# A change to a kernel

A Trainium2 kernel in Tile. Each change is traced through the code before it is run; then its result is given, and at the end why.

## The inputs

The reference program's inputs, by name, type and shape:

~~~text
x: float32 [8, 48, 48, 192]
L0_conv_in_proj_w: float32 [768, 192]
L0_conv_conv_w: float32 [384, 1, 3, 3]
L0_conv_conv_b: float32 [384]
L0_conv_x_proj_w: float32 [4, 44, 384]
L0_conv_dt_w: float32 [4, 384, 12]
L0_conv_dt_bias: float32 [4, 384]
L0_conv_A_logs: float32 [1536, 16]
L0_conv_Ds: float32 [1536]
L0_conv_ln_w: float32 [384]
L0_conv_ln_b: float32 [384]
L0_conv_out_proj_w: float32 [192, 384]
L1_conv_in_proj_w: float32 [4, 768, 192]
L1_conv_conv_w: float32 [4, 384, 1, 3]
L1_conv_conv_b: float32 [4, 384]
L1_conv_x_proj_w: float32 [4, 44, 384]
L1_conv_dt_proj_w: float32 [4, 384, 12]
L1_conv_dt_proj_b: float32 [4, 384]
L1_conv_A_log: float32 [4, 384, 16]
L1_conv_D_skip: float32 [4, 384]
L1_conv_out_proj_w: float32 [4, 192, 384]
~~~

## The kernel

This version passes the check below.

~~~python
from contextlib import ExitStack
import numpy as np
import concourse.bass as bass
import concourse.tile as tile
from concourse import mybir
from concourse.masks import make_identity
from concourse._compat import with_exitstack
F32 = mybir.dt.float32
AF = mybir.ActivationFunctionType
ALU = mybir.AluOpType
PSUM = bass.MemoryType.PSUM
DRAM = bass.MemoryType.DRAM
NIMG = 8
S = 48
L = S * S
C = 192
CP = 96
NM = 2
DI = 384
P = 128
NJ = 3
N = 16
R = 12
E = R + 2 * N
RT = 8
T = RT * S
NC = L // T
TB = T // P
NS = 2
NSEG = N * NJ
MID = (10, 26)
GROUP = 6
DIRECT = ((5, 11), (5, 11))
EVERY = (99, 6)
def mirrored(ap):
    (pstep, pnum), (step, num) = ap.ap
    return bass.AP(ap.tensor, ap.offset + (num - 1) * step, [(pstep, pnum), (-step, num)])
def rows(ap):
    return ap.rearrange("p (a b) -> p a b", b=S)
class Common:
    def __init__(self, ctx, tc):
        self.tc, self.nc = tc, tc.nc
        nc = self.nc
        self.const = ctx.enter_context(tc.tile_pool(name="const", bufs=1))
        self.ps_y = ctx.enter_context(tc.tile_pool(name="ps_y", bufs=1, space=PSUM))
        self.ps_b = ctx.enter_context(tc.tile_pool(name="ps_b", bufs=3, space=PSUM))
        self.ps_w = ctx.enter_context(tc.tile_pool(name="ps_w", bufs=1, space=PSUM))
        self.dram = ctx.enter_context(tc.tile_pool(name="dram", bufs=1, space=DRAM))
        self.bcd = ctx.enter_context(tc.tile_pool(name="bcd", bufs=3, space=DRAM))
        self.later = []
        self.free = [0, 1]
        self.ident = self.const.tile([P, P], F32, name="ident")
        make_identity(nc, self.ident)
        self.gmat = self.const.tile([CP, CP], F32, name="gmat")
        nc.gpsimd.memset(self.gmat, 1.0 / GROUP)
        g3 = self.gmat.rearrange("p (g c) -> p g c", c=GROUP)
        ng = CP // GROUP
        nc.gpsimd.affine_select(
            out=g3, in_=g3, compare_op=ALU.is_ge, fill=0.0,
            base=0, pattern=[[-GROUP, ng], [0, GROUP]], channel_multiplier=1,
        )
        nc.gpsimd.affine_select(
            out=g3, in_=g3, compare_op=ALU.is_ge, fill=0.0,
            base=GROUP - 1, pattern=[[GROUP, ng], [0, GROUP]], channel_multiplier=-1,
        )
    def tables(self):
        self.nc.scalar.preload_act_table_set("natural_log_exp_and_others")
    def bank(self, name):
        while not self.free:
            yield None
        k = self.free.pop(0)
        return self.ps_w.tile([P, 512], F32, tag=f"wk{k}", name=name), k
    def give(self, k):
        self.free.append(k)
    def negative_exp(self, a):
        self.nc.scalar.activation(a, a, AF.Exp)
        self.nc.vector.tensor_scalar(a, a, -1.0, None, ALU.mult)
    def diagonals(self, out, w):
        for i in range(w.shape[1]):
            self.nc.vector.tensor_scalar(out[:, i, :], self.ident, w[:, i : i + 1], None, ALU.mult)
    def group_norm(self, pool, st, scale, shift, eps):
        nc = self.nc
        mv = pool.tile([CP, NM, 2], F32, tag="gn_mv", name="gn_mv", bufs=2)
        for m in range(NM):
            nc.vector.bn_aggr(mv[:, m, :], st[:, m].rearrange("p c s -> p (c s)"))
        mean = pool.tile([CP, NM], F32, tag="gn_mean", name="gn_mean", bufs=2)
        ps, k = yield from self.bank("gn_ps")
        nc.tensor.matmul(ps[:CP, :NM], self.gmat, mv[:, :, 0], start=True, stop=True)
        yield 1, 2
        nc.vector.tensor_copy(mean, ps[:CP, :NM])
        d = pool.tile([CP, NM], F32, tag="gn_d", name="gn_d", bufs=2)
        nc.vector.tensor_tensor(d, mv[:, :, 0], mean, ALU.subtract)
        nc.vector.tensor_tensor(d, d, d, ALU.mult)
        nc.vector.tensor_tensor(d, d, mv[:, :, 1], ALU.add)
        yield 0, 2
        nc.tensor.matmul(ps[:CP, 2 * NM : 3 * NM], self.gmat, d, start=True, stop=True)
        yield 1, 2
        nc.vector.tensor_scalar(scale, ps[:CP, 2 * NM : 3 * NM], eps, None, ALU.add)
        self.give(k)
        nc.scalar.activation(scale, scale, AF.Sqrt)
        self.tables()
        yield 0, 2
        nc.vector.reciprocal(scale, scale)
        nc.vector.scalar_tensor_tensor(shift, mean, -1.0, scale, ALU.mult, ALU.mult)
        yield 0, 1
    def project(self, pool, pair):
        nc = self.nc
        dts = []
        bc = self.bcd.tile([2, N, T], F32, tag="bc", name="bc")
        bt = pool.tile([P, 2, TB, E], F32, tag="bt", name="bt", bufs=2)
        for i, item in enumerate(pair):
            wts = item["wts"]
            ps, k = yield from self.bank("xd_ps")
            psv = rows(ps[:E, :T])
            for j in range(NJ):
                nc.tensor.matmul(
                    psv, wts["xp"][:, j, :], item["u"](j), start=(j == 0), stop=(j == NJ - 1)
                )
                yield 1, j // (NJ - 1)
            xd = pool.tile([E, T], F32, tag="xd", name="xd", bufs=1)
            nc.scalar.copy(xd, ps[:E, :T])
            self.give(k)
            nc.sync.dma_start(bc[i], xd[R + N : E, :])
            yield 0, 2
            ps, k = yield from self.bank("bt_ps")
            for b in range(TB):
                nc.tensor.transpose(
                    ps[:, b * E : (b + 1) * E], xd[:, b * P : (b + 1) * P], self.ident[:E, :E]
                )
            yield 0.5, 1
            nc.scalar.copy(bt[:, i].rearrange("p b e -> p (b e)"), ps[:, : TB * E])
            self.give(k)
            while item["before"] and not item["before"].get("decayed"):
                yield None
            dt = pool.tile([P, NJ, T], F32, tag="dt", name="dt", bufs=3)
            dts.append(dt)
            for j in range(NJ):
                ps, k = yield from self.bank("dt_ps")
                nc.tensor.matmul(
                    ps[:, :T], wts["dtw"][:, j * P : (j + 1) * P], xd[:R, :], start=True, stop=True
                )
                yield 0.7, 1
                nc.vector.tensor_scalar(
                    dt[:, j, :], ps[:, :T], wts["dtb"][:, j : j + 1], None, ALU.add
                )
                self.give(k)
            item.update(bt=bt[:, i], bc=bc[i])
        yield 0, 1
        for item, dt in zip(pair, dts):
            nc.scalar.activation(dt, dt, AF.Softplus)
            item["dt"] = dt
        self.tables()
    def product(self, pool, item, j):
        if j == 0:
            item["du"] = pool.tile([P, NJ, T], F32, tag="du", name="du", bufs=2)
        self.nc.gpsimd.tensor_tensor(
            rows(item["du"][:, j, :]), rows(item["dt"][:, j, :]), item["u"](j), ALU.mult
        )
        item["multiplied"] = j == NJ - 1
    def turned(self, pool, item):
        nc, du = self.nc, item["du"]
        dtu = pool.tile([P, TB, DI], F32, tag="dtu", name="dtu", bufs=2)
        for b in range(TB):
            ps, k = yield from self.bank("du_ps")
            for j in range(NJ):
                nc.tensor.transpose(
                    ps[:, j * P : (j + 1) * P], du[:, j, b * P : (b + 1) * P], self.ident
                )
            yield 0.5, 1
            nc.scalar.copy(dtu[:, b, :], ps[:, :DI])
            self.give(k)
        item["dtu"] = dtu
    def spread(self, pool, bc, n):
        t = pool.tile([P, 2, T], F32, tag="cc", name="cc", bufs=3)
        row = bc[n : n + 2, :]
        src = bass.AP(row.tensor, row.offset, [(0, P), (1, 2 * T)])
        self.nc.sync.dma_start(t.rearrange("p n t -> p (n t)"), src)
        return t
    def stream(self, pool, items, direct, every, begin, decay, scan, finish, rate, held):
        nc = self.nc
        total = len(items) * NSEG
        das, bts, ccs, bps, hs = {}, {}, {}, {}, {}
        work = self.later
        state = dict(credit=0.0)
        def advance(s, until=None):
            state["credit"] = min(state["credit"] + rate, 2 * rate)
            tried = set()
            while "dt" not in until if until else state["credit"] > 0:
                able = [w for w in work if (until or w[1] <= s) and id(w) not in tried]
                if not able:
                    return
                w = min(able, key=lambda w: w[0])
                try:
                    did = next(w[2])
                except StopIteration:
                    work.remove(w)
                    continue
                if did is None:
                    tried.add(id(w))
                    continue
                tried.clear()
                state["credit"] -= did[0]
                w[1] = s + did[1]
        def decays(s):
            i, r = divmod(s, NSEG)
            n, j = divmod(r, NJ)
            item = items[i]
            if s % NS == 0:
                das[s // NS] = decay()
            a, views = das[s // NS]
            dst, src = views(a[:, s % NS, :], item["dt"][:, j, :])
            nc.scalar.activation(dst, src, AF.Exp, scale=item["A"][:, j, n : n + 1])
            item["decayed"] = r == NSEG - 1
        def fetch(s):
            i, r = divmod(s, NSEG)
            if r % (2 * NJ) == 0:
                ccs[i, r // (2 * NJ)] = self.spread(pool, items[i]["bc"], r // NJ)
        tiles = [(n, b) for n in range(N) if n not in direct for b in range(TB)]
        def weigh(s):
            i, r = divmod(s, NSEG)
            item = items[i]
            p, r = divmod(r, 2 * NJ)
            todo = [(n, b) for n in (2 * p, 2 * p + 1) if n not in direct for b in range(TB)]
            if r >= len(todo):
                return
            n, b = todo[r]
            if b == 0:
                bts[i, n] = pool.tile([P, TB, DI], F32, tag="bT", name="bT", bufs=3)
            to, of, by = bts[i, n][:, b, :], item["dtu"][:, b, :], item["bt"][:, b, R + n : R + n + 1]
            if tiles.index((n, b)) % every == every - 1:
                nc.gpsimd.tensor_tensor(to, of, by.to_broadcast((P, DI)), ALU.mult)
            else:
                nc.scalar.activation(to, of, AF.Copy, scale=by)
        def place(s):
            i, r = divmod(s, NSEG)
            n, j = divmod(r, NJ)
            item = items[i]
            bps[s] = ps = self.ps_b.tile([P, 512], F32, tag="b", name="b")
            for b in range(TB):
                if n in direct:
                    of = item["bt"][:, b, R + n : R + n + 1].to_broadcast((P, P))
                else:
                    of = bts[i, n][:, b, j * P : (j + 1) * P]
                nc.tensor.transpose(ps[:, b * P : (b + 1) * P], of, self.ident)
        def multiply(s):
            i, r = divmod(s, NSEG)
            n, j = divmod(r, NJ)
            if n in direct:
                b = bps[s][:, :T]
                nc.vector.tensor_tensor(b, b, items[i]["du"][:, j, :], ALU.mult)
        def gather(f):
            i, r = divmod(f * NS, NSEG)
            p, r = divmod(r // NS, NJ)
            cc, h = ccs[i, p], hs[f]
            c = cc if r == 1 else cc[:, r // 2, :].unsqueeze(1).to_broadcast((P, NS, T))
            nc.gpsimd.tensor_tensor(h, h, c, ALU.mult)
        def add(s):
            i, r = divmod(s, NSEG)
            n, j = divmod(r, NJ)
            item = items[i]
            if r == 0:
                item["sum"] = [
                    self.ps_y.tile([P, 512], F32, tag=f"y{b}", name="y") for b in range(TB)
                ]
            h = hs[s // NS]
            for b in range(TB):
                nc.tensor.matmul(
                    item["sum"][b][:, j * P : (j + 1) * P], h[:, s % NS, b * P : (b + 1) * P],
                    self.ident, is_transpose=True, skip_group_check=True,
                    start=(n == 0 and j == 0), stop=(n == N - 1 and j == NJ - 1),
                )
            if s % NS == NS - 1:
                del hs[s // NS]
        def leave(item):
            yt = pool.tile([P, TB, DI], F32, tag="yt", name="yt", bufs=1)
            for b in range(TB):
                nc.scalar.copy(yt[:, b, :], item["sum"][b][:, :DI])
            def y(j):
                ps, k = yield from self.bank("yb_ps")
                for b in range(TB):
                    nc.tensor.transpose(
                        ps[:, b * P : (b + 1) * P], yt[:, b, j * P : (j + 1) * P], self.ident
                    )
                yield 0.5, 1
                return ps[:, :T], k
            item["y"] = y
            return finish(item)
        def prepare(p):
            yield from begin(p)
            yield from self.project(pool, items[2 * p : 2 * p + 2])
        for i, item in enumerate(items):
            item["before"] = items[i - 3] if i >= 3 else None
        DECAY, WEIGH, FETCH, PLACE, ADD = 5, 8, 10, 2, 5
        for _ in prepare(0):
            pass
        for j in range(NJ):
            self.product(pool, items[0], j)
        for _ in self.turned(pool, items[0]):
            pass
        adds = []
        for s in range(-FETCH, total + ADD + 2):
            i, r = divmod(s, NSEG)
            if 0 <= s < total and i + 1 < len(items):
                if r == ADD + 2 and i % 2 == 0 and i + 2 < len(items):
                    work.append([s + NSEG + MID[1] - ADD - 6, s, prepare(i // 2 + 1)])
                at, odd = divmod(r - MID[i % 2], 2)
                if 0 <= at < NJ and not odd:
                    advance(s, items[i + 1])
                    self.product(pool, items[i + 1], at)
                elif at == NJ and not odd:
                    work.append([(i + 1) * NSEG - WEIGH - 1, s, self.turned(pool, items[i + 1])])
            if 0 <= s + FETCH < total:
                fetch(s + FETCH)
            if 0 <= s + WEIGH < total:
                weigh(s + WEIGH)
            if 0 <= s + DECAY < total:
                decays(s + DECAY)
            if 0 <= s + PLACE < total:
                place(s + PLACE)
            if 0 <= s < total:
                if r % NS == 0:
                    hs[s // NS] = pool.tile([P, NS, T], F32, tag="h", name="h", bufs=held)
                multiply(s)
                scan(items[i], r, hs[s // NS], das[s // NS][0], bps.pop(s))
                if r % NS == NS - 1:
                    das.pop(s // NS)
            if s > 0 and s % NS == 0 and s <= total:
                gather(s // NS - 1)
            if s >= 0:
                advance(s)
            if 0 <= s - ADD < total:
                adds.append(s - ADD)
            if i == 0 or not ADD <= r < ADD + 2:
                for at in adds[:2]:
                    add(at)
                del adds[:2]
            if r == ADD - 1 and i > 0:
                work.append([s + NSEG // 2, s + 3, leave(items[i - 1])])
        while work:
            s += 1
            advance(s)
@with_exitstack
def layer0(ctx, cm, x, x2, w, norm):
    tc, nc = cm.tc, cm.nc
    wp = ctx.enter_context(tc.tile_pool(name="l0_w", bufs=1))
    pool = ctx.enter_context(tc.tile_pool(name="l0_p", bufs=2))
    def load(name):
        t = wp.tile(list(w[name].shape), F32, name=f"l0_{name}")
        nc.scalar.dma_start(t, w[name])
        return t
    cw, cb, xp, dtw, dtb = [load(n) for n in ("conv_w", "conv_b", "xp", "dtw", "dtb")]
    A, D, lnw, lnb, wout = [load(n) for n in ("A", "D", "ln_w", "ln_b", "out")]
    cm.negative_exp(A)
    diag = wp.tile([P, NJ * 9, P], F32, name="l0_diag")
    cm.diagonals(diag, cw.rearrange("p j k -> p (j k)"))
    dsum = wp.tile([P, NJ], F32, name="l0_dsum")
    nc.vector.tensor_tensor(dsum, D[:, 0, :], D[:, 1, :], ALU.add)
    nc.vector.tensor_tensor(dsum, dsum, D[:, 2, :], ALU.add)
    nc.vector.tensor_tensor(dsum, dsum, D[:, 3, :], ALU.add)
    ones = wp.tile([P, P], F32, name="l0_ones")
    nc.gpsimd.memset(ones, 1.0 / DI)
    eps = wp.tile([P, 1], F32, name="l0_eps")
    nc.gpsimd.memset(eps, 1e-6)
    pad = wp.tile([P, S + 2, S + 2], F32, name="pad")
    nc.gpsimd.memset(pad, 0.0)
    u = wp.tile([P, NJ, L], F32, name="u")
    acc = wp.tile([P, NJ, L], F32, name="acc")
    carry = wp.tile([P, N * NJ], F32, name="carry")
    win = wp.tile(list(w["in"].shape), F32, name="l0_in")
    zs = [cm.dram.tile([P, NJ, L], F32, name=f"z{b}") for b in range(NIMG)]
    vs = [cm.dram.tile([P, NJ, L], F32, name=f"v{b}") for b in range(NIMG)]
    def piece(b, c):
        xc = pool.tile([CP, NM, T], F32, tag="xc", name="xc", bufs=4)
        nc.sync.dma_start(xc, x[b][:, :, c * T : (c + 1) * T])
        return xc
    stats, done = {}, set()
    def prologue(b):
        gn = pool.tile([CP, 2, NM], F32, tag="gn", name="gn", bufs=2)
        nc.sync.dma_start(win, w["in"])
        st = pool.tile([CP, NM, NC, 6], F32, tag="gn_st", name="gn_st", bufs=1)
        nxt = piece(b, 0)
        for c in range(NC):
            xc, nxt = nxt, piece(b, c + 1) if c + 1 < NC else None
            yield 0, 4
            for m in range(NM):
                nc.vector.bn_stats(st[:, m, c, :], xc[:, m, :])
        yield from cm.group_norm(pool, st, gn[:, 0], gn[:, 1], 1e-5)
        wb = pool.tile([P, 2 * NJ], F32, tag="wb", name="wb", bufs=1)
        ps, k = yield from cm.bank("wb_ps")
        for j in range(2 * NJ):
            for m in range(NM):
                nc.tensor.matmul(
                    ps[:, j : j + 1], win[:, m, j * P : (j + 1) * P], gn[:, 1, m : m + 1],
                    start=(m == 0), stop=(m == NM - 1),
                )
            yield 0.5, j // (2 * NJ - 1)
        nc.vector.tensor_copy(wb, ps[:, : 2 * NJ])
        cm.give(k)
        for m in range(NM):
            nc.scalar.activation(win[:, m, :], win[:, m, :], AF.Copy, scale=gn[:, 0, m : m + 1])
        for j in range(NJ):
            nxt = piece(b, 0)
            yield 0, 8
            for c in range(NC):
                xc, nxt = nxt, piece(b, c + 1) if c + 1 < NC else None
                for i in (j, NJ + j):
                    ps, k = yield from cm.bank("xi_ps")
                    for m in range(NM):
                        nc.tensor.matmul(
                            ps[:, :T], win[:, m, i * P : (i + 1) * P], xc[:, m, :],
                            start=(m == 0), stop=(m == NM - 1),
                        )
                        yield 1, m
                    if i < NJ:
                        nc.vector.tensor_scalar(
                            pad[:, 1 + c * RT : 1 + (c + 1) * RT, 1 : S + 1], rows(ps[:, :T]),
                            wb[:, i : i + 1], None, ALU.add,
                        )
                    else:
                        z = pool.tile([P, T], F32, tag="v", name="zv", bufs=2)
                        nc.scalar.activation(z, ps[:, :T], AF.Identity, bias=wb[:, i : i + 1])
                        nc.sync.dma_start(zs[b][:, j, c * T : (c + 1) * T], z)
                    cm.give(k)
            yield 0, 2
            for c in range(NC):
                ps, k = yield from cm.bank("cv_ps")
                for t in range(9):
                    ky, kx = divmod(t, 3)
                    nc.tensor.matmul(
                        rows(ps[:, :T]), diag[:, j * 9 + t, :],
                        pad[:, c * RT + ky : (c + 1) * RT + ky, kx : kx + S],
                        start=(t == 0), stop=(t == 8),
                    )
                    yield 1, t // 8
                v = pool.tile([P, T], F32, tag="v", name="v", bufs=2)
                nc.scalar.activation(v, ps[:, :T], AF.Identity, bias=cb[:, j : j + 1])
                cm.give(k)
                nc.sync.dma_start(vs[b][:, j, c * T : (c + 1) * T], v)
        done.add(b)
    def enter(b, part):
        q = slice(part * L // 3, (part + 1) * L // 3)
        if part == 0:
            assert b in done
            for i in range(3):
                qi = slice(i * L // 3, (i + 1) * L // 3)
                nc.sync.dma_start(u[:, :, qi], vs[b][:, :, qi])
            yield 0, 8
        nc.scalar.activation(u[:, :, q], u[:, :, q], AF.Silu)
        cm.tables()
        yield 0, 4
    def tail(b, c):
        cs = slice(c * T, (c + 1) * T)
        a = acc[:, :, cs]
        xr = piece(b, c)
        yield 0, 1
        ps, k = yield from cm.bank("mu_ps")
        for j in range(NJ):
            nc.tensor.matmul(ps[:, :T], ones, a[:, j, :], start=(j == 0), stop=(j == NJ - 1))
            yield 1, j // (NJ - 1)
        nc.vector.tensor_tensor(
            a, a, ps[:, :T].unsqueeze(1).to_broadcast((P, NJ, T)), ALU.subtract
        )
        cm.give(k)
        yield 0, 1
        sq = pool.tile([P, NJ, T], F32, tag="z", name="sq", bufs=1)
        nc.scalar.activation(sq, a, AF.Square)
        yield 0, 2
        ps, k = yield from cm.bank("var_ps")
        for j in range(NJ):
            nc.tensor.matmul(ps[:, :T], ones, sq[:, j, :], start=(j == 0), stop=(j == NJ - 1))
            yield 1, j // (NJ - 1)
        rs = sq[:, 0, :]
        nc.scalar.activation(rs, ps[:, :T], AF.Ln, bias=eps)
        cm.give(k)
        nc.scalar.activation(rs, rs, AF.Exp, scale=-0.5)
        yield 0, 2
        nc.vector.tensor_tensor(a, a, rs.unsqueeze(1).to_broadcast((P, NJ, T)), ALU.mult)
        yield 0, 1
        z = pool.tile([P, NJ, T], F32, tag="z", name="z", bufs=1)
        nc.sync.dma_start(z, zs[b][:, :, cs])
        for j in range(NJ):
            nc.scalar.activation(
                a[:, j, :], a[:, j, :], AF.Identity,
                bias=lnb[:, j : j + 1], scale=lnw[:, j : j + 1],
            )
        yield 0, 8
        yield 0, 1
        nc.scalar.activation(z, z, AF.Silu)
        cm.tables()
        yield 0, 2
        for j in range(NJ):
            nc.gpsimd.tensor_tensor(a[:, j, :], a[:, j, :], z[:, j, :], ALU.mult)
            yield 0, 2
        if c == 0:
            stats[b] = pool.tile([CP, NM, NC, 6], F32, tag="x2_st", name="x2_st", bufs=1)
        st = stats[b]
        for m in range(NM):
            ps, k = yield from cm.bank("o_ps")
            for j in range(NJ):
                nc.tensor.matmul(
                    ps[:CP, :T], wout[:, j, m * CP : (m + 1) * CP], a[:, j, :],
                    start=(j == 0), stop=(j == NJ - 1),
                )
                yield 1, j // (NJ - 1)
            nc.vector.tensor_tensor(xr[:, m, :], xr[:, m, :], ps[:CP, :T], ALU.add)
            cm.give(k)
            nc.vector.bn_stats(st[:, m, c, :], xr[:, m, :])
        nc.sync.dma_start(x2[b][:, :, cs], xr)
        if c == NC - 1:
            yield from cm.group_norm(pool, st, norm[:, b, 0], norm[:, b, 1], 1e-5)
        done.add((b, c))
    def seen(t, j, k, c):
        order = "p (h w) -> p h w" if k % 2 == 0 else "p (h w) -> p w h"
        return t[:, j, :].rearrange(order, w=S)[:, c * RT : (c + 1) * RT, :]
    items = []
    for b in range(NIMG):
        for k in range(4):
            rev = k >= 2
            order = range(NC - 1, -1, -1) if rev else range(NC)
            for n, c in enumerate(order):
                items.append(dict(
                    b=b, k=k, c=c, reverse=rev, start=(n == 0), last=(n == NC - 1), A=A[:, k],
                    wts=dict(xp=xp[:, k], dtw=dtw[:, k, :], dtb=dtb[:, k, :]),
                    u=lambda j, k=k, c=c: seen(u, j, k, c),
                ))
    per = 4 * NC
    def begin(p):
        b, i = divmod(2 * p, per)
        if i < NC:
            while p > 0 and not items[2 * p - 1].get("multiplied"):
                yield None
            yield from enter(b, i // 2)
    def decay():
        return pool.tile([P, NS, T], F32, tag="a", name="a", bufs=4), lambda a, dt: (a, dt)
    def scan(item, at, h, a, b):
        order = mirrored if item["reverse"] else (lambda v: v)
        if item["start"] and at == 0:
            nc.gpsimd.memset(carry, 0.0)
        s = at % NS
        nc.vector.tensor_tensor_scan(
            order(h[:, s, :]), order(a[:, s, :]), order(b[:, :T]),
            carry[:, at : at + 1], ALU.mult, ALU.add,
        )
        if s == NS - 1 and not item["last"]:
            nc.gpsimd.tensor_copy(
                carry[:, at + 1 - NS : at + 1], h[:, :, 0 if item["reverse"] else T - 1]
            )
    def finish(item):
        b, k, c, y = item["b"], item["k"], item["c"], item["y"]
        for j in range(NJ):
            yj, bank = yield from y(j)
            yj = rows(yj)
            a = seen(acc, j, k, c)
            if k == 0:
                nc.vector.scalar_tensor_tensor(
                    a, seen(u, j, k, c), dsum[:, j : j + 1], yj, ALU.mult, ALU.add
                )
            else:
                nc.vector.tensor_tensor(a, a, yj, ALU.add)
            cm.give(bank)
    tails = {}
    def closing(item):
        b, k, c = item["b"], item["k"], item["c"]
        if k == 0 and b > 0:
            while (b - 1, c) not in done:
                yield next(tails[b - 1], (0, 0))
        yield from finish(item)
        if k == 3 and item["last"]:
            tails[b] = meanwhile(b)
            cm.later.append([1e9, 0, tails[b]])
    def meanwhile(b):
        for c in range(NC):
            yield from tail(b, c)
        if b + 2 < NIMG:
            yield from prologue(b + 2)
    for _ in prologue(0):
        pass
    if NIMG > 1:
        cm.later.append([1e9, 0, prologue(1)])
    cm.stream(pool, items, DIRECT[0], EVERY[0], begin, decay, scan, closing, 0.55, 5)
@with_exitstack
def layer1_stage(ctx, cm, stage, src, x2, dst, w, norm):
    tc, nc = cm.tc, cm.nc
    wp = ctx.enter_context(tc.tile_pool(name=f"s{stage}_w", bufs=1))
    pool = ctx.enter_context(tc.tile_pool(name=f"s{stage}_p", bufs=2))
    def load(name):
        v = w[name]
        v = v[:, 2 * stage : 2 * stage + 2]
        t = wp.tile(list(v.shape), F32, name=f"s{stage}_{name}")
        nc.scalar.dma_start(t, v)
        return t
    win, cw, cb, xp, dtw, dtb = [load(n) for n in ("in", "conv_w", "conv_b", "xp", "dtw", "dtb")]
    A, D, wout = [load(n) for n in ("A", "D", "out")]
    cm.negative_exp(A)
    K = 3
    das = [wp.tile([P, NS, T], F32, name=f"s{stage}_da{i}") for i in range(6)]
    for da in das:
        nc.gpsimd.memset(da.rearrange("p n (s t) -> p (n s) t", t=S)[:, :, 0], 0.0)
    def lines(xn, m, d):
        r = rows(xn[:, m, :])
        if d == 0:
            return r
        part, seqs, (step, num) = r.ap
        return bass.AP(r.tensor, r.offset + (num - 1) * step, [part, seqs, (-step, num)])
    raws, xns = {}, {}
    def fetch(b):
        raws[b] = wp.tile([CP, NM, L], F32, tag="raw", name="raw")
        nc.sync.dma_start(raws[b], src[b])
    made, gated, finished = set(), set(), set()
    def inputs(p):
        b, c = divmod(p, NC)
        xn = xns[p % 2] = pool.tile([CP, NM, T], F32, tag="xn", name="xn", bufs=2)
        for m in range(NM):
            to = rows(xn[:, m, :])
            of = raws[b][:, m, :].rearrange("p (b a) -> p a b", a=S)[:, c * RT : (c + 1) * RT, :]
            if stage == 0:
                nc.scalar.activation(
                    to, of, AF.Identity,
                    scale=norm[:, b, 0, m : m + 1], bias=norm[:, b, 1, m : m + 1],
                )
            else:
                nc.scalar.copy(to, of)
        if c == NC - 1 and b + 1 < NIMG:
            fetch(b + 1)
        yield 0, 2
        for d in range(2):
            while 2 * p + d >= 5 and 2 * p + d - 5 not in finished:
                yield None
            u = pool.tile([P, NJ, T], F32, tag="u", name="u", bufs=5)
            for j in range(NJ):
                ps, bank = yield from cm.bank("xi_ps")
                for m in range(NM):
                    nc.tensor.matmul(
                        rows(ps[:, :T]), win[:, d, m, j * P : (j + 1) * P], lines(xn, m, d),
                        start=(m == 0), stop=(m == NM - 1),
                    )
                    yield 1, m
                uj, xi = rows(u[:, j, :]), rows(ps[:, :T])
                nc.scalar.activation(
                    uj, xi, AF.Identity, scale=cw[:, d, K - 1, j : j + 1], bias=cb[:, d, j : j + 1]
                )
                yield 0, 1
                for t in range(1, K):
                    nc.vector.scalar_tensor_tensor(
                        uj[:, :, t:], xi[:, :, : S - t], cw[:, d, K - 1 - t, j : j + 1], uj[:, :, t:],
                        ALU.mult, ALU.add,
                    )
                cm.give(bank)
            items[2 * p + d].update(own=u, u=lambda j, u=u: rows(u[:, j, :]))
        made.add(p)
    def gates(p):
        for d in range(2):
            while p > 1 and 2 * p - 3 not in finished:
                yield None
            items[2 * p + d]["z"] = z = pool.tile([P, NJ, T], F32, tag="z", name="z", bufs=4)
            for j in range(NJ):
                ps, bank = yield from cm.bank("z_ps")
                for m in range(NM):
                    nc.tensor.matmul(
                        rows(ps[:, :T]), win[:, d, m, DI + j * P : DI + (j + 1) * P],
                        lines(xns[p % 2], m, d), start=(m == 0), stop=(m == NM - 1),
                    )
                    yield 1, m
                nc.scalar.copy(z[:, j, :], ps[:, :T])
                cm.give(bank)
        gated.add(p)
    def begin(p):
        if p == 0:
            yield from inputs(0)
        else:
            while p not in made or p - 1 not in gated:
                yield None
        yield 0, 1
        for d in range(2):
            nc.scalar.activation(items[2 * p + d]["own"], items[2 * p + d]["own"], AF.Silu)
            if p > 0:
                silu_z(2 * p - 2 + d)
        due = (2 * p + 1) * NSEG - 4
        cm.later.append([due, 0, gates(p)])
        if p + 1 < len(items) // 2:
            cm.later.append([due, 0, inputs(p + 1)])
        yield 0, 4
    def silu_z(i):
        nc.scalar.activation(items[i]["z"], items[i]["z"], AF.Silu)
        items[i]["gate"] = items[i]["z"]
    turn = [0]
    def decay():
        da = das[turn[0] % len(das)]
        turn[0] += 1
        return da, lambda a, dt: (rows(a)[:, :, 1:], rows(dt)[:, :, 1:])
    def scan(item, at, h, a, b):
        s = at % NS
        nc.vector.tensor_tensor_scan(h[:, s, :], a[:, s, :], b[:, :T], 0.0, ALU.mult, ALU.add)
    def finish(item):
        b, d, c, y, u = (item[n] for n in ("b", "d", "c", "y", "own"))
        p = b * NC + c
        if p + 1 == len(items) // 2 and d == 0:
            while p not in gated:
                yield None
            silu_z(2 * p)
            silu_z(2 * p + 1)
        while "gate" not in item:
            yield None
        z = item["gate"]
        cs = slice(c * T, (c + 1) * T)
        for j in range(NJ):
            yj, bank = yield from y(j)
            nc.vector.scalar_tensor_tensor(
                u[:, j, :], u[:, j, :], D[:, d, j : j + 1], yj, ALU.mult, ALU.add
            )
            cm.give(bank)
            yield 0, 1
            nc.gpsimd.tensor_tensor(z[:, j, :], z[:, j, :], u[:, j, :], ALU.mult)
        if d == 0:
            finished.add(2 * p)
            return
        yield 0, 2
        both = (item["other"]["z"], z)
        o = pool.tile([CP, NM, T], F32, tag="o", name="o", bufs=1)
        if stage == 1:
            nc.sync.dma_start(o, x2[b][:, :, cs])
        for m in range(NM):
            ps, bank = yield from cm.bank("o_ps")
            for e in range(2):
                for j in range(NJ):
                    nc.tensor.matmul(
                        ps[:CP, :T], wout[:, e, j, m * CP : (m + 1) * CP], both[e][:, j, :],
                        start=(e == 0 and j == 0), stop=(e == 1 and j == NJ - 1),
                    )
                    yield 1, int(e == 1 and j == NJ - 1)
            if stage == 0:
                nc.scalar.copy(o[:, m, :], ps[:CP, :T])
            else:
                nc.vector.tensor_tensor(o[:, m, :], o[:, m, :], ps[:CP, :T], ALU.add)
            cm.give(bank)
        nc.sync.dma_start(dst[b][:, :, cs], o)
        finished.add(2 * p + 1)
    items = []
    for b in range(NIMG):
        for c in range(NC):
            for d in range(2):
                items.append(dict(
                    b=b, d=d, c=c, A=A[:, d], wts=dict(xp=xp[:, d], dtw=dtw[:, d, :], dtb=dtb[:, d, :])
                ))
            items[-1]["other"] = items[-2]
    fetch(0)
    cm.stream(pool, items, DIRECT[1], EVERY[1], begin, decay, scan, finish, 0.58, 7)
@with_exitstack
def whole(ctx, tc, x, out, w0, w1):
    cm = Common(ctx, tc)
    x2 = [cm.dram.tile([CP, NM, L], F32, name=f"x2_{b}") for b in range(NIMG)]
    xw = [cm.dram.tile([CP, NM, L], F32, name=f"xw_{b}") for b in range(NIMG)]
    norm = cm.const.tile([CP, NIMG, 2, NM], F32, name="norm")
    with tc.manual_schedule(engines=None):
        layer0(cm, [x[b] for b in range(NIMG)], x2, w0, norm)
        layer1_stage(cm, 0, x2, None, xw, w1, norm)
        layer1_stage(cm, 1, xw, x2, [out[b] for b in range(NIMG)], w1, norm)
def laid_out(a):
    def inner(v):
        v = v.reshape(*v.shape[:-1], NJ, P)
        return np.moveaxis(v, -1, 0)
    def model(v):
        v = v.reshape(*v.shape[:-2], NM, CP, v.shape[-1])
        return np.moveaxis(v, -2, 0)
    t = {}
    t["x"] = a["x"].reshape(NIMG, L, NM, CP).transpose(0, 3, 2, 1)
    g = lambda n: a["L0_conv_" + n]
    t["w0_in"] = model(g("in_proj_w").T)
    t["w0_conv_w"] = np.moveaxis(inner(g("conv_w").reshape(DI, 9).T), 1, 2)
    t["w0_conv_b"] = inner(g("conv_b"))
    t["w0_xp"] = np.moveaxis(inner(g("x_proj_w")), 2, 3)
    t["w0_dtw"] = g("dt_w").transpose(2, 0, 1)
    t["w0_dtb"] = inner(g("dt_bias"))
    t["w0_A"] = np.moveaxis(inner(g("A_logs").reshape(4, DI, N).transpose(0, 2, 1)), 2, 3)
    t["w0_D"] = inner(g("Ds").reshape(4, DI))
    t["w0_ln_w"] = inner(g("ln_w"))
    t["w0_ln_b"] = inner(g("ln_b"))
    t["w0_out"] = np.moveaxis(inner(g("out_proj_w")), 1, 2)
    g = lambda n: a["L1_conv_" + n]
    t["w1_in"] = model(g("in_proj_w").transpose(0, 2, 1))
    t["w1_conv_w"] = inner(g("conv_w").reshape(4, DI, 3).transpose(0, 2, 1))
    t["w1_conv_b"] = inner(g("conv_b"))
    t["w1_xp"] = np.moveaxis(inner(g("x_proj_w")), 2, 3)
    t["w1_dtw"] = g("dt_proj_w").transpose(2, 0, 1)
    t["w1_dtb"] = inner(g("dt_proj_b"))
    t["w1_A"] = np.moveaxis(inner(g("A_log").transpose(0, 2, 1)), 2, 3)
    t["w1_D"] = inner(g("D_skip"))
    t["w1_out"] = np.moveaxis(inner(g("out_proj_w")), 2, 3)
    return {k: np.ascontiguousarray(v) for k, v in t.items()}
def kernel(**inputs):
    import concourse.bacc as _bacc
    from concourse.bass_utils import run_bass_kernel_spmd as _run
    t = laid_out({k: np.asarray(v) for k, v in inputs.items()})
    nc = _bacc.Bacc("TRN2", target_bir_lowering=False, num_devices=1)
    aps = {
        k: nc.dram_tensor(f"in_{k}", v.shape, mybir.dt.from_np(v.dtype), kind="ExternalInput").ap()
        for k, v in t.items()
    }
    out = nc.dram_tensor("out_0", (NIMG, CP, NM, L), F32, kind="ExternalOutput").ap()
    w0 = {k[3:]: v for k, v in aps.items() if k.startswith("w0_")}
    w1 = {k[3:]: v for k, v in aps.items() if k.startswith("w1_")}
    with tile.TileContext(nc) as tc:
        whole(tc, aps["x"], out, w0, w1)
    r = _run(nc, [{f"in_{k}": v for k, v in t.items()}], core_ids=[0])
    y = r.results[0]["out_0"]
    return y.transpose(0, 3, 2, 1).reshape(NIMG, S, S, C)
~~~

## The check

Each version is built for the chip and then run in the instruction-level simulator with its race detector on. The run must end, and the outputs must be finite and agree with the reference within bounds. A version can fail by a data race, a semaphore race, a deadlock, NaN or inf, wrong values, a read of memory that it has not written, or a refusal by the build. The simulator fills memory that was never written with NaN and refuses most reads of bytes that still belong to an earlier tile. Tile gives a tile its slot at its first write; tiles of one tag take their slots in the order in which the code first writes them, while other ready work may be reordered; a deadlock over slots is found when the kernel is built.

## Change 1, to the kernel above

~~~diff
--- before.py
+++ after.py
@@ -31,7 +31,7 @@
 MID = (10, 26)
 GROUP = 6
 DIRECT = ((5, 11), (5, 11))
-EVERY = (99, 6)
+EVERY = (99, 5)
 def mirrored(ap):
     (pstep, pnum), (step, num) = ap.ap
     return bass.AP(ap.tensor, ap.offset + (num - 1) * step, [(pstep, pnum), (-step, num)])
@@ -334,6 +334,13 @@
                 for at in adds[:2]:
                     add(at)
                 del adds[:2]
+            if "diag" in items[min(i, len(items) - 1)] and 0 <= r - 2 * ADD < NJ * TB and i < len(items):
+                j, b = divmod(r - 2 * ADD, TB)
+                nc.tensor.matmul(
+                    items[i]["sum"][b][:, j * P : (j + 1) * P],
+                    items[i]["own"][:, j, b * P : (b + 1) * P], items[i]["diag"][:, j, :],
+                    start=False, stop=False, skip_group_check=True,
+                )
             if r == ADD - 1 and i > 0:
                 work.append([s + NSEG // 2, s + 3, leave(items[i - 1])])
         while work:
@@ -579,21 +586,24 @@
         cm.later.append([1e9, 0, prologue(1)])
     cm.stream(pool, items, DIRECT[0], EVERY[0], begin, decay, scan, closing, 0.55, 5)
 @with_exitstack
-def layer1_stage(ctx, cm, stage, src, x2, dst, w, norm):
+def layer1(ctx, cm, x2, xw, dst, w, norm):
     tc, nc = cm.tc, cm.nc
-    wp = ctx.enter_context(tc.tile_pool(name=f"s{stage}_w", bufs=1))
-    pool = ctx.enter_context(tc.tile_pool(name=f"s{stage}_p", bufs=2))
+    wp = ctx.enter_context(tc.tile_pool(name="l1_w", bufs=1))
+    pool = ctx.enter_context(tc.tile_pool(name="l1_p", bufs=2))
+    per = NIMG * NC
     def load(name):
-        v = w[name]
-        v = v[:, 2 * stage : 2 * stage + 2]
-        t = wp.tile(list(v.shape), F32, name=f"s{stage}_{name}")
-        nc.scalar.dma_start(t, v)
+        t = wp.tile(list(w[name].shape), F32, name=f"l1_{name}")
+        nc.scalar.dma_start(t, w[name])
         return t
-    win, cw, cb, xp, dtw, dtb = [load(n) for n in ("in", "conv_w", "conv_b", "xp", "dtw", "dtb")]
-    A, D, wout = [load(n) for n in ("A", "D", "out")]
+    def part(name, v):
+        t = wp.tile(list(v.shape), F32, tag=f"l1_{name}", name=f"l1_{name}")
+        nc.sync.dma_start(t, v)
+        return t
+    cb, cw, dtb, A, D, wout = [load(n) for n in ("conv_b", "conv_w", "dtb", "A", "D", "out")]
     cm.negative_exp(A)
     K = 3
-    das = [wp.tile([P, NS, T], F32, name=f"s{stage}_da{i}") for i in range(6)]
+    own = {}
+    das = [wp.tile([P, NS, T], F32, name=f"l1_da{i}") for i in range(6)]
     for da in das:
         nc.gpsimd.memset(da.rearrange("p n (s t) -> p (n s) t", t=S)[:, :, 0], 0.0)
     def lines(xn, m, d):
@@ -603,16 +613,22 @@
         part, seqs, (step, num) = r.ap
         return bass.AP(r.tensor, r.offset + (num - 1) * step, [part, seqs, (-step, num)])
     raws, xns = {}, {}
-    def fetch(b):
-        raws[b] = wp.tile([CP, NM, L], F32, tag="raw", name="raw")
-        nc.sync.dma_start(raws[b], src[b])
+    def place_of(p):
+        stage, i = divmod(p, per)
+        return (stage, *divmod(i, NC))
+    def fetch(stage, b):
+        raws[stage, b] = wp.tile([CP, NM, L], F32, tag="raw", name="raw")
+        nc.sync.dma_start(raws[stage, b], xw[b] if stage else x2[b])
     made, gated, finished = set(), set(), set()
     def inputs(p):
-        b, c = divmod(p, NC)
+        stage, b, c = place_of(p)
+        if p % per == 0:
+            for d in range(2):
+                own["u", d] = part(f"u{d}", w["in"][:, 2 * stage + d, :, :DI])
         xn = xns[p % 2] = pool.tile([CP, NM, T], F32, tag="xn", name="xn", bufs=2)
         for m in range(NM):
             to = rows(xn[:, m, :])
-            of = raws[b][:, m, :].rearrange("p (b a) -> p a b", a=S)[:, c * RT : (c + 1) * RT, :]
+            of = raws[stage, b][:, m, :].rearrange("p (b a) -> p a b", a=S)[:, c * RT : (c + 1) * RT, :]
             if stage == 0:
                 nc.scalar.activation(
                     to, of, AF.Identity,
@@ -620,8 +636,8 @@
                 )
             else:
                 nc.scalar.copy(to, of)
-        if c == NC - 1 and b + 1 < NIMG:
-            fetch(b + 1)
+        if c == NC - 1 and p + 1 < 2 * per:
+            fetch(*place_of(p + 1)[:2])
         yield 0, 2
         for d in range(2):
             while 2 * p + d >= 5 and 2 * p + d - 5 not in finished:
@@ -631,24 +647,30 @@
                 ps, bank = yield from cm.bank("xi_ps")
                 for m in range(NM):
                     nc.tensor.matmul(
-                        rows(ps[:, :T]), win[:, d, m, j * P : (j + 1) * P], lines(xn, m, d),
+                        rows(ps[:, :T]), own["u", d][:, m, j * P : (j + 1) * P], lines(xn, m, d),
                         start=(m == 0), stop=(m == NM - 1),
                     )
                     yield 1, m
                 uj, xi = rows(u[:, j, :]), rows(ps[:, :T])
                 nc.scalar.activation(
-                    uj, xi, AF.Identity, scale=cw[:, d, K - 1, j : j + 1], bias=cb[:, d, j : j + 1]
+                    uj, xi, AF.Identity, scale=cw[:, 2 * stage + d, K - 1, j : j + 1],
+                    bias=cb[:, 2 * stage + d, j : j + 1],
                 )
                 yield 0, 1
                 for t in range(1, K):
                     nc.vector.scalar_tensor_tensor(
-                        uj[:, :, t:], xi[:, :, : S - t], cw[:, d, K - 1 - t, j : j + 1], uj[:, :, t:],
-                        ALU.mult, ALU.add,
+                        uj[:, :, t:], xi[:, :, : S - t], cw[:, 2 * stage + d, K - 1 - t, j : j + 1],
+                        uj[:, :, t:], ALU.mult, ALU.add,
                     )
                 cm.give(bank)
             items[2 * p + d].update(own=u, u=lambda j, u=u: rows(u[:, j, :]))
         made.add(p)
     def gates(p):
+        stage, b, c = place_of(p)
+        if p % per == 0:
+            for d in range(2):
+                own["z", d] = part(f"z{d}", w["in"][:, 2 * stage + d, :, DI:])
+            yield 0, 4
         for d in range(2):
             while p > 1 and 2 * p - 3 not in finished:
                 yield None
@@ -657,7 +679,7 @@
                 ps, bank = yield from cm.bank("z_ps")
                 for m in range(NM):
                     nc.tensor.matmul(
-                        rows(ps[:, :T]), win[:, d, m, DI + j * P : DI + (j + 1) * P],
+                        rows(ps[:, :T]), own["z", d][:, m, j * P : (j + 1) * P],
                         lines(xns[p % 2], m, d), start=(m == 0), stop=(m == NM - 1),
                     )
                     yield 1, m
@@ -665,6 +687,20 @@
                 cm.give(bank)
         gated.add(p)
     def begin(p):
+        stage, b, c = place_of(p)
+        if p % per == 0:
+            own["xp"] = part("xp", w["xp"][:, 2 * stage : 2 * stage + 2])
+            own["dtw"] = part("dtw", w["dtw"][:, 2 * stage : 2 * stage + 2])
+            own["diag"] = wp.tile([P, 2, NJ, P], F32, tag="diag", name="l1_diag")
+            for d in range(2):
+                cm.diagonals(own["diag"][:, d], D[:, 2 * stage + d])
+        for d in range(2):
+            items[2 * p + d].update(
+                diag=own["diag"][:, d], A=A[:, 2 * stage + d],
+                wts=dict(
+                    xp=own["xp"][:, d], dtw=own["dtw"][:, d], dtb=dtb[:, 2 * stage + d],
+                ),
+            )
         if p == 0:
             yield from inputs(0)
         else:
@@ -692,8 +728,8 @@
         s = at % NS
         nc.vector.tensor_tensor_scan(h[:, s, :], a[:, s, :], b[:, :T], 0.0, ALU.mult, ALU.add)
     def finish(item):
-        b, d, c, y, u = (item[n] for n in ("b", "d", "c", "y", "own"))
-        p = b * NC + c
+        p, d, y = item["p"], item["d"], item["y"]
+        stage, b, c = place_of(p)
         if p + 1 == len(items) // 2 and d == 0:
             while p not in gated:
                 yield None
@@ -705,12 +741,8 @@
         cs = slice(c * T, (c + 1) * T)
         for j in range(NJ):
             yj, bank = yield from y(j)
-            nc.vector.scalar_tensor_tensor(
-                u[:, j, :], u[:, j, :], D[:, d, j : j + 1], yj, ALU.mult, ALU.add
-            )
+            nc.vector.tensor_tensor(z[:, j, :], z[:, j, :], yj, ALU.mult)
             cm.give(bank)
-            yield 0, 1
-            nc.gpsimd.tensor_tensor(z[:, j, :], z[:, j, :], u[:, j, :], ALU.mult)
         if d == 0:
             finished.add(2 * p)
             return
@@ -724,7 +756,7 @@
             for e in range(2):
                 for j in range(NJ):
                     nc.tensor.matmul(
-                        ps[:CP, :T], wout[:, e, j, m * CP : (m + 1) * CP], both[e][:, j, :],
+                        ps[:CP, :T], wout[:, 2 * stage + e, j, m * CP : (m + 1) * CP], both[e][:, j, :],
                         start=(e == 0 and j == 0), stop=(e == 1 and j == NJ - 1),
                     )
                     yield 1, int(e == 1 and j == NJ - 1)
@@ -733,18 +765,14 @@
             else:
                 nc.vector.tensor_tensor(o[:, m, :], o[:, m, :], ps[:CP, :T], ALU.add)
             cm.give(bank)
-        nc.sync.dma_start(dst[b][:, :, cs], o)
+        nc.sync.dma_start((dst if stage else xw)[b][:, :, cs], o)
         finished.add(2 * p + 1)
     items = []
-    for b in range(NIMG):
-        for c in range(NC):
-            for d in range(2):
-                items.append(dict(
-                    b=b, d=d, c=c, A=A[:, d], wts=dict(xp=xp[:, d], dtw=dtw[:, d, :], dtb=dtb[:, d, :])
-                ))
-            items[-1]["other"] = items[-2]
-    fetch(0)
-    cm.stream(pool, items, DIRECT[1], EVERY[1], begin, decay, scan, finish, 0.58, 7)
+    for p in range(2 * per):
+        items += [dict(p=p, d=0), dict(p=p, d=1)]
+        items[-1]["other"] = items[-2]
+    fetch(0, 0)
+    cm.stream(pool, items, DIRECT[1], EVERY[1], begin, decay, scan, finish, 0.6, 7)
 @with_exitstack
 def whole(ctx, tc, x, out, w0, w1):
     cm = Common(ctx, tc)
@@ -753,8 +781,7 @@
     norm = cm.const.tile([CP, NIMG, 2, NM], F32, name="norm")
     with tc.manual_schedule(engines=None):
         layer0(cm, [x[b] for b in range(NIMG)], x2, w0, norm)
-        layer1_stage(cm, 0, x2, None, xw, w1, norm)
-        layer1_stage(cm, 1, xw, x2, [out[b] for b in range(NIMG)], w1, norm)
+        layer1(cm, x2, xw, [out[b] for b in range(NIMG)], w1, norm)
 def laid_out(a):
     def inner(v):
         v = v.reshape(*v.shape[:-1], NJ, P)
~~~

### Trace

1. The diff, hunk by hunk.
- `EVERY` second entry 6 to 5: more `weigh` products go to GpSimd.
- `stream`: a new PE matmul into `items[i]["sum"][b]` (tags `y0`..`y2`), with lhsT `own` and rhs `diag`.
- `layer1_stage` becomes `layer1`: one pool pair, both stages in one stream. Whole weights are kept for `conv_w`, `conv_b`, `dtb`, `A`, `D` and `out`. Single-slot tags `l1_u0/u1`, `l1_z0/z1`, `l1_xp`, `l1_dtw` and `diag` are refilled for stage 1.
- `place_of`, `fetch(stage, b)`: tag `raw`, one slot, source x2 or xw.
- `inputs`, `gates`, `begin`: reloads at `p % per == 0`, with per = 8*6 = 48.
- `finish`: D leaves the Vector op, and z is multiplied by the PSUM result on Vector.
- `items`: 192 entries. Rate goes from 0.58 to 0.6.

2. Meaning of the new matmul. T = 384 and TB = 3, so it runs for r = 10..18 with (j, b) = (0,0), (0,1), (0,2), (1,0) up to (2,2). The output is out[time, ch] = sum over k of u[k, time]*diag[k, ch] = D*u transposed, the same layout that `add` leaves. The operands are SBUF fp32 [128,128] and the output is 512 B per partition inside one bank, so it is legal. Layer 0 items have no `diag` key. At s = -10..-1, r is 38..47, so r - 10 is outside 0..8.

3. Are the has_written bits right at r = 10? For i > 0, adds 0 and 1 come at r = 7, 2 and 3 at r = 8, and 4 at r = 9. Each bank's start (n = 0, j = 0) and the columns of j = 1, 2 are written by then. The Trainium skill's PSUM page says a matmul without first_mm adds where the bit is set, and that an fp32 transpose does set it. The stop comes with segment 47. The sum is right: y plus D*u, read by `leave`, then times z. The old code formed (D*u + y)*z, so the values agree.

4. Is `own` SiLU'd and alive at r = 10..18? `begin` applies Silu before `dt` exists, and `dt` precedes the item's decays. The u slot is reused only after `finished` of item 2p+d-5. That closes.

5. Space in `layer1`, bytes per partition: raw 18432, das 18432, xn 6144, u 23040, z 18432, o 3072, dt 13824, du 9216, dtu 9216, cc 9216, bT 13824, yt 4608, h 21504, bt 2112, xd 1536. Sum 172608. Weights: in 12288, out 9216, diag 3072, dtw 3072, xp 1056, A 768, small about 300. Total about 202400; constants add roughly 1.1 KiB. The usable space is about 208 KiB, so it fits by about 9 KB.

6. Reload of `l1_u*` at `inputs(48)`. It is queued by `begin(47)`, which held until 47 was in `made`, so every read of the old u weights is already written in the code. `l1_z*` in `gates(48)`: it is queued after `begin(48)` has seen 47 in `gated`. `l1_xp` and `l1_dtw` at `begin(48)`: their last readers are in `project` of pair 47. That finished before item 94 had `dt`, and `prepare(48)` is appended only at item 94, r = 7. All three have old readers first, new writer after.

7. `raw`: `fetch(1, 0)` comes at p = 47 after both of its copies out of `raw`. It reads xw[0], stored about 40 pairs earlier. xw[7] is read by the fetch at p = 89, long after p = 47. These close.

8. Reload of `diag`. Lines: `own["diag"] = wp.tile([P, 2, NJ, P], F32, tag="diag", name="l1_diag")` and `cm.diagonals(...)`, with one slot since `wp` has bufs=1. They stand at the head of `begin`, before any yield and before `while p not in made or p - 1 not in gated`. Question: are all reads of the stage 0 `diag` already written when `begin(48)` takes its first step?

9. Timeline, with item 94 starting at step 0. At r = 7 `prepare(48)` is appended with deadline 7 + 48 + 26 - 5 - 6 = 70. Reads of the old `diag`: item 94 at steps 10..18, item 95 at steps 48 + 10 = 58 to 66. `dt` of item 96 must exist at item 95, r = 26, which is step 74. So the question is whether the first `next` on `prepare(48)` comes before step 66.

10. Work ahead of it by deadline: rest of `gates(47)` and `inputs(48)` (due 44, at most 24 credits together, with part done before), `leave(93)` (due 28, about 13.5 credits) and `turned(95)` (due 39, 1.5 credits). Steps 7 to 66 give about 35 credits. `gates` and `inputs` were queued by `begin(47)` well before step 0, so much of the 24 is spent. In addition, each `yield 1, m` with m = 1 and each `yield 0, 1` leaves its entry unable until a later step, and when no entry with an earlier deadline is able, `min(able, ...)` picks `prepare(48)` if credit is positive. `able` tests `w[1] <= s` (unless `until` is given) and `tried`, not the deadline. Its first step therefore falls well before 66, and nothing in `begin` holds it for item 95.

11. Consequence. Vector receives the writes of the new `diag` before the scans of item 95. The old tile's slot is freed only after its last reader, item 95's matmul at step 66. On PE that matmul follows `add`s of item 95 whose `h` comes from Vector scans. Those scans stand behind the new `diag` writes in Vector's order, so the cycle is Vector diag write, old tile release, PE matmul, `add` of item 95, Vector scan, Vector diag write.

12. Could the Vector write simply be moved later? The body runs under `tc.manual_schedule(engines=None)`, whose definition is not printed. The code holds each slot reuse by hand (`finished`, `decayed`, `multiplied`), which makes sense only if issue follows the code's order. No such hold exists for `diag`. With two items of reads outstanding in one slot, the cycle stands.

13. Remaining places. `finish` on Vector reads one PSUM input and z from SBUF, which is legal. The GpSimd share in `weigh` reads only SBUF. `xns[p % 2]` is unchanged.

14. Weighing. Values, PSUM flags, space and the other reloads close. The one-slot `diag` rewritten at the stage boundary, ahead of the last readers of its old contents, is the first fault to be met, and a cycle over slots is found at build. The forecast is a deadlock, with the residual doubt in how far the scheduler may defer the Vector write.

Verdict before the run: it deadlocks (chance of passing: 11 in 100).

### Result

The version deadlocked.

~~~text
DeadlockException: Deadlock detected!
Tile l1_diag_198800 (needed by I-198801, InstTensorScalarPtr from kernel.py::80) is waiting for a slot of tag 'diag' of pool 'l1_w' (bufs=1); all of that tag's slots are held by l1_diag_134785.
Tile cc_198921 (needed by I-198922, InstDMACopy from kernel.py::177) is waiting for a slot of tag 'cc' (without tag= or offset=, a tile's tag is its name) of pool 'l1_p' (bufs=3); all of that tag's slots are held by cc_198655, cc_198729, cc_198816.
Tile b_198849 (needed by I-198850, InstMatmult from kernel.py::244) is waiting for a slot of tag 'b' (without tag= or offset=, a tile's tag is its name) of pool 'ps_b' (bufs=3); all of that tag's slots are held by b_198779, b_198787, b_198819.
Tile bT_198908 (needed by I-198909, InstActivation from kernel.py::233) is waiting for a slot of tag 'bT' (without tag= or offset=, a tile's tag is its name) of pool 'l1_p' (bufs=3); all of that tag's slots are held by bT_198718, bT_198753, bT_198864.
If the tiles on a line above must be live at the same time, raise bufs= for their tag or give some of them another tag.
  line 829, in kernel: with tile.TileContext(nc) as tc:
~~~

## Trying a fix

Steps 8 to 11 found this fault: `l1_diag_198800`, first written by I-198801 in `diagonals`, waits for the one slot of tag `diag`, held by `l1_diag_134785`. Both stages' tables must coexist until item 95's last read, so that tag needs two slots.

~~~diff
--- before.py
+++ after.py
@@ -692,5 +692,5 @@
             own["xp"] = part("xp", w["xp"][:, 2 * stage : 2 * stage + 2])
             own["dtw"] = part("dtw", w["dtw"][:, 2 * stage : 2 * stage + 2])
-            own["diag"] = wp.tile([P, 2, NJ, P], F32, tag="diag", name="l1_diag")
+            own["diag"] = wp.tile([P, 2, NJ, P], F32, tag="diag", name="l1_diag", bufs=2)
             for d in range(2):
                 cm.diagonals(own["diag"][:, d], D[:, 2 * stage + d])
~~~

Only `begin(0)` and `begin(48)` make a `diag` tile, so with two slots neither write waits for a release, and items 94 and 95 keep the old table. The cost is 3072 bytes per partition: about 202368 becomes 205440, plus about 1 KiB of constants, below the usable space of about 208 KiB. The other reloads follow their last readers in the code. What remains is a fault in the simulated run that the build stop hid. Chance of passing: 88 in 100.

The patched version passed the check.

The run confirms that a second slot for `diag` is enough for the check; the patched version was not run on a chip. The patch cures the fault and keeps the change whole, at 3072 bytes per partition. "Both stages' tables must coexist" and "needs two slots" are too strong: a hold in `begin` until item 95's last `diag` matmul is written, at step 66, is another place to mend, untested here.

## Why change 1 failed

The deciding rule is in the check's text: a tile takes its slot at its first write, so a tile in a one-slot tag can be written only after the last reader of the tile before it. Here that reader itself waits on later Vector work. The message names the waiting `diag` write, its one slot and the old tile that holds it; the rest of the circle is read from the code.

Before the change, each stage was a separate stream with its own weight pool, and `finish` read `D` as loaded. No table was refilled while an item still had to read the old one.

On a chip. The build stops while the instructions are being ordered, so no program exists and nothing reaches a chip.

The trace in hindsight. The forecast was right and by the right cause; steps 8 to 11 decided it. Step 10's "well before 66" rests on an estimate of credits, and the refusal shows that the write came too early. Step 12 leaned on the unprinted `manual_schedule`, and its "holds each slot reuse by hand" is too wide: the tags `cc`, `bT`, `h` and `yt` have no such hold, and `multiplied` guards the layer 0 tile `u`, which is refilled in place. The patched version passed, so no second fault showed behind this one, as step 14 expected of the values, flags, space and other reloads.

To carry over. When per-stage constants move into a one-slot tag refilled inside a merged stream, compare the earliest step of the refill with the last step that reads the old tile, and check whether that reader depends on later work of the engine doing the refill.
